# A change to a kernel

A Trainium2 kernel in Tile for eight cores. Each change is traced through the code before it is run; then its result is given, and at the end why.

## The kernel

This version passes the check below. Parts that the changes do not touch are left out, as marked.

~~~python
import concourse.bass as bass
import concourse.tile as tile
from concourse import mybir
from concourse.masks import make_identity
from concourse.libnrt import PhysicalAddress
from concourse.replica_groups import get_dma_mask_from_physical, logical_to_physical_core_id
BF = mybir.dt.bfloat16
F32 = mybir.dt.float32
ACT = mybir.ActivationFunctionType
ALU = mybir.AluOpType
AX = mybir.AxisListType
NEG = -1.0e30
EVERY = 16.5
CAP = 64
LIMIT = 0x42800000
def input_shard_spec():
    b = ("core_a", "core_b", "hbm")
    h, ab = "hbm", ("core_a", "core_b")
    return {"x": (b, None, None), "ctx_512": (b, None, None), "L0_attn_w_out": (None, b), "L0_attn_D": (b,),
            "L0_xattn_Wq": (h, ab), "L0_xattn_Wout": (h, ab), "L0_xattn_Wkv_expand": (b, None)}
def is_ap(x):
    return hasattr(x, "tensor") and hasattr(x, "free_size")
class Lane:
    def __init__(self, board, engine, kind):
        self.board, self.engine, self.kind, self.free = board, engine, kind, 0.0
    def __getattr__(self, name):
        f = getattr(self.engine, name)
        if name in ("dma_start", "remote_dma"):
            return f
        def call(*a, **k):
            aps = [x for x in list(a) + list(k.values()) if is_ap(x)]
            out = k["out"] if "out" in k else aps[0]
            self.board.note(self, name, out, [x for x in aps if x is not out], k)
            return f(*a, **k)
        return call
    def cost(self, name, out, ins, k):
        n = max(x.free_size() for x in [out] + ins)
        psum = any("PSUM" in str(x.space) for x in [out] + ins)
        half = all("bfloat16" in str(x.dtype) for x in [out] + ins)
        scal = sum(1 for x in ins if x.free_size() == 1 and n > 1)
        if self.kind == "act":
            return n / 1200.0 + (0.051 if psum else 0.093) + 0.093 * scal
        if self.kind == "pool":
            return 0.505 if k.get("op") == ALU.pow else n / 500.0 + 0.08 if name == "tensor_tensor" else n / 980.0 + 0.05
        fast = half and name in ("tensor_copy", "tensor_tensor", "tensor_scalar") and not (psum and name == "tensor_tensor")
        return n / (1920.0 if fast else 960.0) + 0.065 + 0.05 * scal
class Board:
    def __init__(self, pe):
        self.pe, self.now, self.keys, self.posted, self.ready, self.last, self.aside = pe, 0.0, {}, [], {}, 0.0, False
        self.slots, self.read, self.gate = [], {}, {}
    def note(self, lane, name, out, ins, k):
        start = max([lane.free] + [self.ready.get(x.tensor.name, 0.0) for x in ins])
        lane.free = start + lane.cost(name, out, ins, k)
        self.ready[out.tensor.name] = lane.free + 0.13
        for x in ins:
            self.read[x.tensor.name] = lane.free + 0.13
        if not self.aside:
            self.last = max(self.last, lane.free + 0.13)
    def slot(self, tile):
        name = tile.tensor.name
        if len(self.slots) == 8:
            old = min(self.slots, key=lambda n: self.read.get(n, 1e9))
            self.slots.remove(old)
            self.gate[name] = self.read.get(old, 0.0)
        self.slots.append(name)
    def step(self, o, ins, cost):
        self.now = max([self.now, self.gate.get(o.tensor.name, 0.0)] + [self.ready.get(x.tensor.name, 0.0) for x in ins]) + cost
        self.ready[o.tensor.name] = self.now + 0.13
    def matmul(self, o, lhsT, rhs, **kw):
        share = 4 if lhsT.shape[0] == 32 else 2 if o.shape[0] == 64 else 1
        self.step(o, [lhsT, rhs], max(o.free_size() * 0.000513 / share, 0.0265))
        self.pe.matmul(o, lhsT, rhs, **kw)
    def transpose(self, o, i, ident):
        self.step(o, [i], max(o.free_size() * 0.000513, 0.0265))
        self.pe.transpose(o, i, ident)
    def post(self, key):
        self.posted.append(key)
    def run(self, *chains):
        live = [[0.0, None, c] for c in chains]
        while live:
            best = None
            for c in live:
                if c[1] is not None:
                    if c[1] not in self.keys:
                        continue
                    c[0], c[1] = max(c[0], self.keys[c[1]]), None
                if best is None or max(c[0], self.now) < max(best[0], self.now):
                    best = c
            assert best is not None, [c[1] for c in live]
            self.now = self.last = max(self.now, best[0])
            try:
                y = next(best[2])
            except StopIteration:
                live.remove(best)
                y = None
            done = max(self.last, self.now)
            for key in self.posted:
                self.keys[key] = done
            self.posted = []
            if isinstance(y, tuple):
                if y[0] == "on":
                    best[1] = y[1]
                else:
                    best[0] = max(best[0], y[1])
            else:
                best[0] = done if y is None else self.now + y
def kernel(tc, ins, outs):
    nc = tc.nc
    out = outs[0]
    D = nc.sync
    T = Board(nc.tensor)
    V, S, G = Lane(T, nc.vector, "dve"), Lane(T, nc.scalar, "act"), Lane(T, nc.gpsimd, "pool")
    E = mybir.EngineType
    with tc.sbuf_pool(name="w", bufs=1) as wp, tc.sbuf_pool(name="a", bufs=1) as ap_, \
            tc.sbuf_pool(name="r", bufs=4) as rp, tc.psum_pool(name="ps", bufs=8) as pp, \
            tc.manual_schedule(engines={E.PE, E.Activation, E.DVE, E.SP, E.Pool}):
        def ps(shape, dtype=F32):
            t = pp.tile(shape, dtype, name="ps", tag="ps")
            T.slot(t[:])
            return t
        def evac(o, i):
            a, v = (e.free + e.cost("tensor_copy", o, [i], {}) for e in (S, V))
            if a < v:
                S.copy(o, i)
            else:
                V.tensor_copy(o, i)
        ident = wp.tile([128, 128], BF, name="ident")
        make_identity(nc, ident[:])
        x_sb = ap_.tile([128, 2, 512], BF, name="x_sb")
        D.dma_start(out=x_sb[:], in_=ins["x"][0].rearrange("(t p) c -> p t c", p=128))
        win_n = wp.tile([128, 16, 512], BF, name="win_n", tag="A")
        win_src = ins["L0_attn_w_in"].rearrange("(k p) c -> p k c", p=128)
        def load_win(q, i):
            q.dma_start(out=win_n[:, 2 * i:2 * i + 2, :], in_=win_src[:, 2 * i:2 * i + 2, :])
# ... lines 135 to 137 left out
        wo_s = wp.tile([128, 4, 128], BF, name="wo_s")
        D.dma_start(out=wo_s[:], in_=ins["L0_attn_w_out"].rearrange("(k p) d -> p k d", p=128))
        wq_s = wp.tile([128, 2, 128], BF, name="wq_s")
        S.dma_start(out=wq_s[:], in_=ins["L0_xattn_Wq"].rearrange("(k p) d -> p k d", p=128))
        wx_s = wp.tile([128, 2, 128], BF, name="wx_s")
        D.dma_start(out=wx_s[:], in_=ins["L0_xattn_Wout"].rearrange("(k p) d -> p k d", p=128))
        wkv_s = wp.tile([128, 128], BF, name="wkv_s")
        S.dma_start(out=wkv_s[:], in_=ins["L0_xattn_Wkv_expand"][:, :])
        for i in (5, 2, 3, 6, 7):
            load_win(D, i)
        dd = wp.tile([128, 1], BF, name="dd")
        G.dma_start(out=dd[:], in_=ins["L0_attn_D"].rearrange("(p k) -> p k", k=1), allow_slow_non_contiguous=True)
        cwr = wp.tile([8, 4 * 128], BF, name="cwr")
        G.dma_start(out=cwr[:], in_=ins["L0_attn_conv_w"].rearrange("(k p) o j -> k (p o j)", p=128))
        cbr = wp.tile([8, 128], BF, name="cbr")
        G.dma_start(out=cbr[:], in_=ins["L0_attn_conv_b"].rearrange("(k p) -> k p", p=128))
        ctx_sb = ap_.tile([128, 2, 128], BF, name="ctx_sb")
        D.dma_start(out=ctx_sb[:], in_=ins["ctx_512"][0].rearrange("(t p) c -> p t c", p=128))
        mine = wp.tile([128, 1152], BF, name="mine", tag="Q1")
        wr = wp.tile([128, 4, 8], BF, name="wr")
        D.dma_start(out=wr[:], in_=ins["L0_ffn_W_router"].rearrange("(k p) e -> p k e", p=128))
        turn = wp.tile([1, 8], BF, name="turn")
        def heavy_loads():
            D.dma_start(out=turn[:], in_=mine[0:1, 0:8])
            for o, i in heavy:
                D.dma_start(out=o, in_=i)
        heavy = []
        wsg = wp.tile([128, 4, 704], BF, name="wsg")
        heavy.append((wsg[:], ins["L0_ffn_Ws_gate"].rearrange("(k p) h -> p k h", p=128)))
        wsu = wp.tile([128, 4, 704], BF, name="wsu")
        heavy.append((wsu[:], ins["L0_ffn_Ws_up"].rearrange("(k p) h -> p k h", p=128)))
        wsd = wp.tile([128, 6, 512], BF, name="wsd")
# ... lines 170 to 172 left out
        weg = wp.tile([128, 4, 2816], BF, name="weg")
        weu = wp.tile([128, 4, 2816], BF, name="weu")
        wed = wp.tile([128, 8, 3, 512], BF, name="wed", tag="A")
# ... lines 176 to 184 left out
        mask = wp.tile([128, 4, 128], BF, name="mask")
        G.memset(mask[:], 0.0)
        G.affine_select(out=mask[:], in_=mask[:], compare_op=ALU.is_ge, fill=NEG, base=0, pattern=[[0, 4], [-1, 128]], channel_multiplier=1)
        tri = wp.tile([128, 128], BF, name="tri")
        G.memset(tri[:], 1.0)
        G.affine_select(out=tri[:], in_=tri[:], compare_op=ALU.is_ge, fill=0.0, base=0, pattern=[[1, 128]], channel_multiplier=-1)
        iota_f = wp.tile([128, CAP], F32, name="iota_f")
        G.iota(iota_f[:], pattern=[[1, CAP]], base=1, channel_multiplier=0, allow_small_or_imprecise_dtypes=True)
        iota = wp.tile([128, CAP], BF, name="iota")
        mhalf = wp.tile([128, 1], F32, name="mhalf")
        V.memset(mhalf[:], -0.5)
        every = wp.tile([128, 8, 1152], BF, name="every", tag="EV")
        xT = wp.tile([128, 4, 256], BF, name="xT", tag="XT")
# ... lines 198 to 219 left out
        cw = wp.tile([128, 4, 8], F32, name="cw")
        selb = wp.tile([8, 8, 128], BF, name="selb", tag="Q2")
        sel4 = wp.tile([128, 4, 128], BF, name="sel4")
        def taps():
            p = ps([128, 4, 8], BF)
            for j in range(4):
                T.transpose(p[:, j, :], cwr[:].rearrange("k (p j) -> k p j", j=4)[:, :, j], ident[0:8, 0:8])
            V.tensor_copy(cw[:], p[:])
            V.tensor_copy(selb[:], ident[0:8, 0:8].unsqueeze(2).broadcast_to([8, 8, 128]))
            G.tensor_copy(iota[:], iota_f[:])
            G.tensor_copy(sel4[:, :, :], ident[:, 0:4].unsqueeze(2).broadcast_to([128, 4, 128]))
            for r in range(1, 4):
                G.tensor_copy(sel4[32 * r:32 * r + 32, :, :], ident[32 * r:32 * r + 32, 32 * r:32 * r + 4].unsqueeze(2).broadcast_to([32, 4, 128]))
        diag = wp.tile([128, 8, 4, 128], BF, name="diag", tag="DG")
        def mkdiag(dt):
            for k in range(4):
                if k == 2:
                    S.activation(diag[:, dt, k, :], ident[:], ACT.Copy, scale=cw[:, k, dt:dt + 1])
                else:
                    (V if k < 2 else G).tensor_scalar(diag[:, dt, k, :], ident[:], cw[:, k, dt:dt + 1], None, op0=ALU.mult)
        winT = wp.tile([128, 4, 2048], BF, name="winT", tag="B")
        xi = [wp.tile([128, 8, 132], BF, name="xi%d" % t, tag="XI%d" % t) for t in range(2)]
        V.memset(xi[0][:, :, 0:4], 0.0)
        hT = [ap_.tile([128, 8, 128], BF, name="hT%d" % t) for t in range(2)]
        def win_T(i):
            p = ps([128, 4, 256], BF)
            for j in range(2):
                for c in range(4):
                    T.transpose(p[:, c, 128 * j:128 * j + 128], win_n[:, 2 * i + j, 128 * c:128 * c + 128], ident[:])
            evac(winT[:, :, 256 * i:256 * i + 256], p[:])
        def silu(z):
            w = rp.tile([128, 512], BF, name="w", tag="w", bufs=4)
            S.activation(w[:], z, ACT.Silu)
            return w
# ... lines 254 to 266 left out
        def mixer(t):
            ts_ = slice(128 * t, 128 * t + 128)
            sg = []
            for g in (0, 2, 1, 3):
                yield ("on", ("win", 2 * g))
                p = ps([128, 4, 128])
                for j in range(4):
                    if j == 2:
                        yield ("on", ("win", 2 * g + 1))
                    o = 512 * g + 128 * j
                    for c in range(4):
                        T.matmul(p[:, j, :], winT[:, c, o:o + 128], xT[:, c, ts_], start=(c == 0), stop=(c == 3))
                if g < 2:
                    if t == 1 and g == 0:
                        G.tensor_copy(xi[1][:, :, 0:4], xi[0][:, :, 128:132])
                    evac(xi[t][:, 4 * g:4 * g + 4, 4:132], p[:])
                    T.post(("xi", t, g))
                else:
                    sg.append(silu(p[:].rearrange("p a b -> p (a b)")))
            if t == 1:
                for i in range(4):
                    V.memset(wed[0:32, 2 * i:2 * i + 2, 2, :], 0.0)
            for g in range(2):
                yield ("on", ("xi", t, g))
                p = ps([128, 4, 128])
                T.matmul(p[:], cbr[:], selb[:, 4 * g:4 * g + 4, :], start=True, stop=False, skip_group_check=True)
                for j in range(4):
                    for k in range(4):
                        T.matmul(p[:, j, :], diag[:, 4 * g + j, k, :], xi[t][:, 4 * g + j, 1 + k:129 + k], start=False, stop=(k == 3), skip_group_check=True)
                sc = silu(p[:].rearrange("p a b -> p (a b)"))
                V.tensor_tensor(hT[t][:, 4 * g:4 * g + 4, :].rearrange("p a b -> p (a b)"), sc[:], sg[g][:], op=ALU.mult)
                T.post(("hT", t, g))
            yield 0.0
            yield ("on", ("hT", t, 0))
            yield ("at", EVERY)
            p = ps([128, 512])
            T.matmul(p[:], ident[:], x_sb[:, t, :], start=True, stop=False)
            for k in range(8):
                if k == 4:
                    yield ("on", ("hT", t, 1))
                T.matmul(p[:], hT[t][:, k, :], every[:, k, 0:512], start=False, stop=(k == 7))
            layernorm_split(p[:], x1h[:, t, :], x1l[:, t, :])
            if t == 1:
                warm = rp.tile([128, 1], F32, name="warm", bufs=1)
                S.activation(warm[:], mhalf[:], ACT.Exp)
            yield
        ctxT = ap_.tile([128, 256], BF, name="ctxT")
        kT = ap_.tile([128, 4, 256], BF, name="kT")
        va = ap_.tile([128, 2, 16, 33], BF, name="va")
        def ctx_kv():
            yield ("at", 7.5)
            p = ps([128, 2, 128], BF)
            for t in range(2):
                T.transpose(p[:, t, :], ctx_sb[:, t, :], ident[:])
            evac(ctxT[:], p[:].rearrange("p a b -> p (a b)"))
            yield ("at", EVERY)
            for i in range(2):
                p = ps([128, 2, 256])
                for j in range(2):
                    T.matmul(p[:, j, :], every[:, 2 * i + j, 1024:1152], ctxT[:], start=True, stop=True)
                evac(kT[:, 2 * i:2 * i + 2, :], p[:])
            V.memset(va[:, :, :, 32:33], 1.0)
            for t in range(2):
                p = ps([128, 16, 32])
                T.matmul(p[:].rearrange("p a b -> p (a b)"), ctxT[:, 128 * t:128 * t + 128], every[:, 4:8, 1024:1152], start=True, stop=True)
                evac(va[:, t, :, 0:32], p[:])
            T.post("kv")
        def ln_stats(v):
            st = rp.tile([128, 6], F32, name="st")
            V.bn_stats(st[:], v)
            mv = rp.tile([128, 2], F32, name="mv")
            V.bn_aggr(mv[:], st[:])
            rs = rp.tile([128, 1], F32, name="rs")
            V.tensor_scalar(rs[:], mv[:, 1:2], 1e-5, None, op0=ALU.add)
            G.tensor_tensor(rs[:], rs[:], mhalf[:], op=ALU.pow)
            return mv, rs
        def layernorm_split(v, hi, lo):
            mv, rs = ln_stats(v)
            V.tensor_scalar(hi, v, mv[:, 0:1], rs[:], op0=ALU.subtract, op1=ALU.mult)
            T.aside = True
            nb = rp.tile([128, 1], F32, name="nb")
            V.scalar_tensor_tensor(nb[:], mv[:, 0:1], -1.0, rs[:], op0=ALU.mult, op1=ALU.mult)
            y32 = rp.tile([128, 512], F32, name="y32", bufs=2)
            S.activation(y32[:], v, ACT.Identity, bias=nb[:], scale=rs[:])
            G.tensor_tensor(lo, y32[:], hi, op=ALU.subtract)
            T.aside = False
        def transpose_act(dst, src):
            p = ps([128, 4, 128], BF)
            for c in range(4):
                T.transpose(p[:, c, :], src[:, 128 * c:128 * c + 128], ident[:])
            evac(dst, p[:])
        x1h = ap_.tile([128, 2, 512], BF, name="x1h")
        x1l = ap_.tile([128, 2, 512], BF, name="x1l")
        x1T = ap_.tile([128, 2, 4, 128], BF, name="x1T")
        x2h = ap_.tile([128, 2, 512], BF, name="x2h")
        x2l = ap_.tile([128, 2, 512], BF, name="x2l")
        x2T = ap_.tile([128, 2, 4, 128], BF, name="x2T")
        x2lT = wp.tile([128, 2, 4, 128], BF, name="x2lT", tag="XT")
        pTb = wp.tile([128, 2, 16, 128], BF, name="pTb", tag="DG")
        pTa = wp.tile([128, 16, 128], BF, name="pTa", tag="C")
        isd = 1.0 / (32.0 ** 0.5)
        def attention(t):
# ... lines 369 to 372 left out
            qT = rp.tile([128, 4, 128], BF, name="qT", bufs=2)
# ... lines 374 to 378 left out
            yield
            yield ("on", "kv")
            nm = rp.tile([128, 4, 32], BF, name="nm", bufs=2)
            V.memset(nm[:], 0.0)
            for t0 in range(0, 4, tp):
                banks = [ps([128, tp, nk]) for r in range(4)]
                for r in range(4):
                    T.matmul(banks[r][:, :, nk - 128:nk], ident[:], mask[:, 0:tp, :], start=True, stop=False, skip_group_check=True)
                for j in range(tp):
                    for r in range(4):
                        rr = slice(32 * r, 32 * r + 32)
                        T.matmul(banks[r][:, j, :], qT[rr, t0 + j, :], kT[rr, t0 + j, 0:nk], start=False, stop=(j == tp - 1), skip_group_check=True)
                for r in range(4):
                    V.tensor_reduce(nm[:, r, t0:t0 + tp], banks[r][:], axis=AX.X, op=ALU.max, negate=True)
                yield None if t0 + tp == 4 else 0.0
            p = ps([128, 128], BF)
            T.transpose(p[:], nm[:].rearrange("p a b -> p (a b)"), ident[:])
            nmT = rp.tile([128, 128], BF, name="nmT", bufs=2)
            evac(nmT[:], p[:])
            pT = [pTa[:]] if t == 0 else [pTb[:, 0], pTb[:, 1]]
            for kt in range(t + 1):
                yield None if kt == 0 else 0.0
                ks = slice(128 * kt, 128 * kt + 128)
                banks = [ps([128, 4, 128]) for r in range(4)]
                for j in range(4):
                    for r in range(4):
                        rr = slice(32 * r, 32 * r + 32)
                        T.matmul(banks[r][:, j, :], kT[rr, j, ks], qT[rr, j, :], start=(j == 0), stop=False, skip_group_check=True)
                for j in range(4):
                    for r in range(4):
                        rr = slice(32 * r, 32 * r + 32)
                        T.matmul(banks[r][:, j, :], sel4[rr, j, :], nmT[rr, :], start=False, stop=(j == 3), skip_group_check=True)
                for r in range(4):
                    pr = pT[kt][:, 4 * r:4 * r + 4, :]
                    S.activation(pr, banks[r][:], ACT.Exp, scale=isd)
                    if kt == t:
                        G.affine_select(out=pr, in_=pr, compare_op=ALU.is_ge, fill=0.0, base=0, pattern=[[0, 4], [1, 128]], channel_multiplier=-1)
            yield
            po = [ps([128, 8, 33]), ps([128, 8, 33])]
            for h in [4 * j + r for i in range(2) for r in range(4) for j in (2 * i, 2 * i + 1)]:
                r, j = h % 4, h // 4
                for kt in range(t + 1):
                    T.matmul(po[h // 8][:, h % 8, :], pT[kt][:, 4 * r + j, :], va[:, kt, h, :], start=(kt == 0 and h in (0, 8)), stop=(kt == t), skip_group_check=True)
            o_n = rp.tile([128, 16, 32], BF, name="o_n", bufs=2)
            rc = rp.tile([128, 16], F32, name="rc")
            for i, q in enumerate(po):
                V.reciprocal(rc[:, 8 * i:8 * i + 8], q[:, :, 32])
                V.tensor_tensor(o_n[:, 8 * i:8 * i + 8, :], q[:, :, 0:32], rc[:, 8 * i:8 * i + 8].unsqueeze(2).broadcast_to([128, 8, 32]), op=ALU.mult)
            yield
            oT = rp.tile([128, 4, 128], BF, name="oT", bufs=2)
            transpose_act(oT[:], o_n[:].rearrange("p a b -> p (a b)"))
            yield
            p = ps([128, 512])
            T.matmul(p[:], ident[:], x1h[:, t, :], start=True, stop=False)
            T.matmul(p[:], ident[:], x1l[:, t, :], start=False, stop=False)
            for c in range(4):
                T.matmul(p[:], oT[:, c, :], every[:, 2 * c:2 * c + 2, 768:1024], start=False, stop=(c == 3))
            layernorm_split(p[:], x2h[:, t, :], x2l[:, t, :])
            yield
            transpose_act(x2T[:, t], x2h[:, t, :])
            T.post(("x2T", t))
            yield
            yield ("at", T.ready[x2l[:].tensor.name])
            transpose_act(x2lT[:, t], x2l[:, t, :])
            yield
        most = rp.tile([1, 1], F32, name="most", bufs=1)
        def router(t, st):
            p = ps([128, 8])
            for c in range(4):
                T.matmul(p[:], x2T[:, t, c, :], wr[:, c, :], start=(c == 0), stop=False)
            for c in range(4):
                T.matmul(p[:], x2lT[:, t, c, :], wr[:, c, :], start=False, stop=(c == 3))
            lg = rp.tile([128, 8], F32, name="lg")
            V.tensor_copy(lg[:], p[:])
            m8 = rp.tile([128, 8], F32, name="m8")
            V.max(m8[:], lg[:])
            mk = rp.tile([128, 8], BF, name="mk%d" % t, bufs=1)
            V.tensor_scalar(mk[:], lg[:], m8[:, 1:2], None, op0=ALU.is_ge)
            T.aside = True
            ex = rp.tile([128, 8], F32, name="ex")
            V.tensor_scalar(ex[:], lg[:], m8[:, 0:1], None, op0=ALU.subtract)
            sm = rp.tile([128, 1], F32, name="sm")
# ... lines 461 to 465 left out
            pos = rp.tile([128, 8], BF, name="pos%d" % t, bufs=1)
            V.tensor_tensor(pos[:], p[:], mk[:], op=ALU.mult)
            P = rp.tile([128, 8, CAP], BF, name="P", bufs=2)
# ... lines 469 to 471 left out
            cmb = rp.tile([128, 8], BF, name="cmb%d" % t, bufs=1)
            V.scalar_tensor_tensor(cmb[:], ex[:], sm[:], mk[:], op0=ALU.mult, op1=ALU.mult)
            Pc = rp.tile([128, 8, CAP], BF, name="Pc", bufs=2)
            G.tensor_tensor(Pc[:], P[:], cmb[:].unsqueeze(2).broadcast_to([128, 8, CAP]), op=ALU.mult)
            T.aside = False
            st["P"], st["Pc"], st["mk"], st["pos"], st["cmb"] = P, Pc, mk, pos, cmb
            T.post(("P", t))
            yield 0.0
            if t == 1:
                p = ps([1, 16])
                T.matmul(p[:, 0:8], tri[:, 127:128], s0["mk"][:], start=True, stop=False, skip_group_check=True)
                T.matmul(p[:, 8:16], tri[:, 127:128], mk[:], start=False, stop=True, skip_group_check=True)
                T.aside = True
                V.tensor_reduce(most[:], p[:], axis=AX.X, op=ALU.max)
                T.aside = False
                T.post("most")
            yield
        def second_pass(acc):
            v, a, g, pe = nc.vector, nc.scalar, nc.gpsimd, nc.tensor
            scr = wp.tile([128, 8, 1152], BF, name="scr", tag="EV")
            flat = scr[:].rearrange("p a b -> p (a b)")
            def part(o, n):
                return flat[:, o:o + n]
            def bank(shape, dtype=F32):
                return pp.tile(shape, dtype, name="ps", tag="ps")
            f3 = "p a b c -> p (a b c)"
            for t, st in enumerate((s0, s1)):
                P = part(0, 8 * CAP).rearrange("p (e s) -> p e s", s=CAP)
                Pc = part(8 * CAP, 8 * CAP).rearrange("p (e s) -> p e s", s=CAP)
                PcT = part(16 * CAP, 512).rearrange("p (i q) -> p i q", q=128)
                Xg = part(1536, 2048).rearrange("p (c s) -> p c s", c=4)
                hr = part(3584, 1536).rearrange("p (e k s) -> p e k s", e=8, k=3)
                Y = part(5120, 2048).rearrange("p (i c) -> p i c", c=512)
                late = rp.tile([128, 8], BF, name="late")
                v.tensor_scalar(late[:], st["pos"][:], float(-CAP), None, op0=ALU.add)
                v.tensor_tensor(P, iota[:].unsqueeze(1).broadcast_to([128, 8, CAP]), late[:].unsqueeze(2).broadcast_to([128, 8, CAP]), op=ALU.is_equal)
                g.tensor_tensor(Pc, P, st["cmb"][:].unsqueeze(2).broadcast_to([128, 8, CAP]), op=ALU.mult)
                for c in range(4):
                    p = bank([128, 8 * CAP])
                    pe.matmul(p[:], x2h[:, t, 128 * c:128 * c + 128], P.rearrange("p e s -> p (e s)"), start=True, stop=True)
                    v.tensor_copy(Xg[:, c, :], p[:])
                p = bank([128, 4, 128], BF)
                for c in range(4):
                    pe.transpose(p[:, c, :], Pc.rearrange("p e s -> p (e s)")[:, 128 * c:128 * c + 128], ident[:])
                v.tensor_copy(PcT, p[:])
                for i in range(4):
                    pg, pu = bank([128, 2, 3, CAP]), bank([128, 2, 3, CAP])
                    for w, p in ((weg, pg), (weu, pu)):
                        for j in range(2):
                            e = 2 * i + j
                            for k in range(3):
                                o = 352 * e + min(128 * k, 224)
                                for c in range(4):
                                    pe.matmul(p[:, j, k, :], w[:, c, o:o + 128], Xg[:, c, CAP * e:CAP * e + CAP], start=(c == 0), stop=(c == 3))
                    th = rp.tile([128, 384], F32, name="th", tag="th", bufs=2)
                    a.activation(th[:], pg[:].rearrange(f3), ACT.Tanh, scale=0.5)
                    w = rp.tile([128, 384], BF, name="w", tag="w", bufs=4)
                    v.scalar_tensor_tensor(w[:], th[:], 1.0, pg[:].rearrange(f3), op0=ALU.add, op1=ALU.mult)
                    v.scalar_tensor_tensor(hr[:, 2 * i:2 * i + 2].rearrange(f3), w[:], 0.5, pu[:].rearrange(f3), op0=ALU.mult, op1=ALU.mult)
                for i in range(4):
                    p = bank([128, 512])
                    for k in range(3):
                        for j in range(2):
                            pe.matmul(p[64 * j:64 * j + 64, :], hr[:, 2 * i + j, k, :], wed[:, 2 * i + j, k, :], start=(k == 0), stop=(k == 2), skip_group_check=True)
                    a.copy(Y[:, i, :], p[:])
                for i in range(4):
                    pe.matmul(acc[t][:], PcT[:, i, :], Y[:, i, :], start=False, stop=False, skip_group_check=True)
        def silu_mul(dst, pg, pu, n):
            th = rp.tile([128, n], F32, name="th", tag="th", bufs=2)
            S.activation(th[:], pg, ACT.Tanh, scale=0.5)
            w = rp.tile([128, n], BF, name="w", tag="w", bufs=4)
            V.scalar_tensor_tensor(w[:], th[:], 1.0, pg, op0=ALU.add, op1=ALU.mult)
            V.scalar_tensor_tensor(dst, w[:], 0.5, pu, op0=ALU.mult, op1=ALU.mult)
        def shared(t, st):
            yield ("on", ("x2T", t))
            hs = hs_all[:, t]
            st["hs"] = hs
            for g in range(2):
                pg, pu = ps([128, 3, 128]), ps([128, 3, 128])
                for w, p in ((wsg, pg), (wsu, pu)):
                    for j in range(3):
                        o = min(128 * (3 * g + j), 576)
                        for c in range(4):
                            T.matmul(p[:, j, :], w[:, c, o:o + 128], x2T[:, t, c, :], start=(c == 0), stop=(c == 3))
                    yield 0.0
                silu_mul(hs[:, 3 * g:3 * g + 3, :].rearrange("p a b -> p (a b)"), pg[:].rearrange("p a b -> p (a b)"), pu[:].rearrange("p a b -> p (a b)"), 384)
            T.post(("hs", t))
        def experts(t, st):
            P, Pc = st["P"], st["Pc"]
            Xg = wp.tile([128, 4, 8 * CAP], BF, name="Xg", tag="SG")
            for c in range(4):
                p = ps([128, 8 * CAP])
                T.matmul(p[:], x2h[:, t, 128 * c:128 * c + 128], P[:].rearrange("p e s -> p (e s)"), start=True, stop=True)
                evac(Xg[:, c, :], p[:])
            T.post(("Xg", t))
            yield 0.0
            PcT = rp.tile([128, 4, 128], BF, name="PcT", bufs=1)
            transpose_act(PcT[:], Pc[:].rearrange("p e s -> p (e s)"))
            yield ("on", ("Xg", t))
            hr = wp.tile([128, 8, 3, CAP], BF, name="hr", tag="Q1")
            for i in range(4):
                pg, pu = ps([128, 2, 3, CAP]), ps([128, 2, 3, CAP])
                for w, p in ((weg, pg), (weu, pu)):
                    for j in range(2):
                        e = 2 * i + j
                        yield ("at", 21.5 + 2.3 * e)
                        for k in range(3):
                            o = 352 * e + min(128 * k, 224)
                            for c in range(4):
                                T.matmul(p[:, j, k, :], w[:, c, o:o + 128], Xg[:, c, CAP * e:CAP * e + CAP], start=(c == 0), stop=(c == 3))
                f = "p a b c -> p (a b c)"
                silu_mul(hr[:, 2 * i:2 * i + 2].rearrange(f), pg[:].rearrange(f), pu[:].rearrange(f), 384)
                T.post(("hr", t, i))
                yield 0.0
            Y = wp.tile([128, 4, 512], BF, name="Y", tag="XI0")
            for i in range(4):
                yield ("on", ("hr", t, i))
                yield ("at", 42.5 if i < 2 else 46.5)
                p = ps([128, 512])
                for k in range(3):
                    for j in range(2):
                        T.matmul(p[64 * j:64 * j + 64, :], hr[:, 2 * i + j, k, :], wed[:, 2 * i + j, k, :], start=(k == 0), stop=(k == 2), skip_group_check=True)
                evac(Y[:, i, :], p[:])
                T.post(("Y", t))
            yield 0.0
            yield ("on", ("hs", t))
            hs = st["hs"]
            if t == 0:
                yield ("on", "most")
                tc.mark_branch_hint_location("late", 0, engines=[E.PE, E.Activation, E.DVE, E.Pool])
                for q, s in enumerate((s0, s1)):
                    s["acc"] = ps([128, 512])
                    T.matmul(s["acc"][:], ident[:], x2h[:, q, :], start=True, stop=False, skip_group_check=True)
            p = st["acc"]
            for k in range(6):
                T.matmul(p[:], hs[:, k, :], wsd[:, k, :], start=False, stop=False, skip_group_check=True)
            T.post(("acc", t))
            if t == 0:
                n = nc.values_load(most[:].bitcast(mybir.dt.int32), engines=[E.PE, E.Activation, E.DVE, E.Pool], min_val=0, max_val=0x43000000,
                                   skip_runtime_bounds_check_because="a count of at most 128 tokens as float32 bits")
                with tc.If(n > LIMIT, preferred_fallthrough_block=True, label="late"):
                    second_pass([s0["acc"], s1["acc"]])
            yield 0.0
            yield ("on", ("Y", t))
            for i in range(4):
                T.matmul(p[:], PcT[:, i, :], Y[:, i, :], start=False, stop=(i == 3), skip_group_check=True)
            mv, rs = ln_stats(p[:])
            y = ap_.tile([128, 512], BF, name="y%d" % t)
            V.tensor_scalar(y[:], p[:], mv[:, 0:1], rs[:], op0=ALU.subtract, op1=ALU.mult)
            st["y"] = y
            yield
        def gather_all(t, y):
            ev = wp.tile([128, 8, 512], BF, name="ev%d" % t, tag="B")
            with tc.collective(replica_groups=[list(range(8))], shared_outs=[ev[:]], sems=1) as cc:
                cc.remote_dma_broadcast_einops(ev[:], y[:], remote_sem=cc.sems[0], repeat="R p f -> S p R f")
                cc.wait_inc(cc.sems[0], 16, acquire=[ev[:]])
            for r in range(0, 8, 4):
                (S if r and t else D).dma_start(out=out[r:r + 4, 128 * t:128 * t + 128, :].rearrange("r p c -> p r c"), in_=ev[:, r:r + 4, :])
        hs_all = wp.tile([128, 2, 6, 128], BF, name="hs", tag="Q2")
        s0, s1 = {}, {}
        def front(t, st):
            yield from mixer(t)
            yield from attention(t)
            yield from router(t, st)
        def back(t, st):
            yield ("on", ("P", t))
            yield from experts(t, st)
            if t == 0:
                gather_all(0, st["y"])
# ... lines 641 to 643 left out
~~~

## The check

Each version is built for the chip and then run in the instruction-level simulator with its race detector on. The run must end, and the outputs must be finite and agree with the reference within bounds. A version can fail by a data race, a semaphore race, a deadlock, NaN or inf, wrong values, a read of memory that it has not written, or a refusal by the build. The simulator fills memory that was never written with NaN and refuses most reads of bytes that still belong to an earlier tile. Tile gives a tile its slot at its first write; tiles of one tag take their slots in the order in which the code first writes them, while other ready work may be reordered; a deadlock over slots is found when the kernel is built.

## Change 1, to the kernel above

~~~diff
--- before.py
+++ after.py
@@ -75,33 +75,38 @@
         self.pe.transpose(o, i, ident)
     def post(self, key):
         self.posted.append(key)
+    def at(self, *xs):
+        return "side", max([x if isinstance(x, float) else self.ready.get(x.tensor.name, 0.0) for x in xs])
+    def spawn(self, chain):
+        self.live.append([0.0, None, chain, True])
     def run(self, *chains):
-        live = [[0.0, None, c] for c in chains]
+        live = self.live = [[0.0, None, c, False] for c in chains]
         while live:
-            best = None
             for c in live:
-                if c[1] is not None:
-                    if c[1] not in self.keys:
-                        continue
+                if c[1] in self.keys:
                     c[0], c[1] = max(c[0], self.keys[c[1]]), None
-                if best is None or max(c[0], self.now) < max(best[0], self.now):
-                    best = c
-            assert best is not None, [c[1] for c in live]
-            self.now = self.last = max(self.now, best[0])
+            can = [c for c in live if c[1] is None]
+            assert can, [c[1] for c in live]
+            side = [c for c in can if c[3] and c[0] <= self.now]
+            best = min(side, key=lambda c: c[0]) if side else min(can, key=lambda c: max(c[0], self.now))
+            if not side:
+                self.now = max(self.now, best[0])
+            self.last = best[0]
             try:
                 y = next(best[2])
             except StopIteration:
                 live.remove(best)
                 y = None
-            done = max(self.last, self.now)
+            done = max(self.last, best[0] if best[3] else self.now)
             for key in self.posted:
                 self.keys[key] = done
             self.posted = []
+            best[3] = False
             if isinstance(y, tuple):
                 if y[0] == "on":
                     best[1] = y[1]
                 else:
-                    best[0] = max(best[0], y[1])
+                    best[0], best[3] = max(best[0], y[1]), y[0] == "side"
             else:
                 best[0] = done if y is None else self.now + y
 def kernel(tc, ins, outs):
@@ -285,7 +290,7 @@
                     sg.append(silu(p[:].rearrange("p a b -> p (a b)")))
             if t == 1:
                 for i in range(4):
-                    V.memset(wed[0:32, 2 * i:2 * i + 2, 2, :], 0.0)
+                    G.memset(wed[0:32, 2 * i:2 * i + 2, 2, :], 0.0)
             for g in range(2):
                 yield ("on", ("xi", t, g))
                 p = ps([128, 4, 128])
@@ -296,6 +301,9 @@
                 sc = silu(p[:].rearrange("p a b -> p (a b)"))
                 V.tensor_tensor(hT[t][:, 4 * g:4 * g + 4, :].rearrange("p a b -> p (a b)"), sc[:], sg[g][:], op=ALU.mult)
                 T.post(("hT", t, g))
+            if t == 1:
+                warm = rp.tile([128, 1], F32, name="warm", bufs=1)
+                S.activation(warm[:], mhalf[:], ACT.Exp)
             yield 0.0
             yield ("on", ("hT", t, 0))
             yield ("at", EVERY)
@@ -305,11 +313,7 @@
                 if k == 4:
                     yield ("on", ("hT", t, 1))
                 T.matmul(p[:], hT[t][:, k, :], every[:, k, 0:512], start=False, stop=(k == 7))
-            layernorm_split(p[:], x1h[:, t, :], x1l[:, t, :])
-            if t == 1:
-                warm = rp.tile([128, 1], F32, name="warm", bufs=1)
-                S.activation(warm[:], mhalf[:], ACT.Exp)
-            yield
+            yield from layernorm_split(p[:], x1h[:, t, :], x1l[:, t, :], ("x1l", t))
         ctxT = ap_.tile([128, 256], BF, name="ctxT")
         kT = ap_.tile([128, 4, 256], BF, name="kT")
         va = ap_.tile([128, 2, 16, 33], BF, name="va")
@@ -340,16 +344,23 @@
             V.tensor_scalar(rs[:], mv[:, 1:2], 1e-5, None, op0=ALU.add)
             G.tensor_tensor(rs[:], rs[:], mhalf[:], op=ALU.pow)
             return mv, rs
-        def layernorm_split(v, hi, lo):
+        def layernorm_split(v, hi, lo, key):
+            yield T.at(v)
             mv, rs = ln_stats(v)
+            yield T.at(rs[:])
             V.tensor_scalar(hi, v, mv[:, 0:1], rs[:], op0=ALU.subtract, op1=ALU.mult)
-            T.aside = True
+            done = V.free + 0.13
             nb = rp.tile([128, 1], F32, name="nb")
             V.scalar_tensor_tensor(nb[:], mv[:, 0:1], -1.0, rs[:], op0=ALU.mult, op1=ALU.mult)
-            y32 = rp.tile([128, 512], F32, name="y32", bufs=2)
-            S.activation(y32[:], v, ACT.Identity, bias=nb[:], scale=rs[:])
-            G.tensor_tensor(lo, y32[:], hi, op=ALU.subtract)
-            T.aside = False
+            def rest():
+                yield T.at(nb[:])
+                y32 = rp.tile([128, 512], F32, name="y32", bufs=2)
+                S.activation(y32[:], v, ACT.Identity, bias=nb[:], scale=rs[:])
+                yield T.at(y32[:])
+                G.tensor_tensor(lo, y32[:], hi, op=ALU.subtract)
+                T.post(key)
+            T.spawn(rest())
+            yield ("at", done)
         def transpose_act(dst, src):
             p = ps([128, 4, 128], BF)
             for c in range(4):
@@ -389,6 +400,7 @@
                         rr = slice(32 * r, 32 * r + 32)
                         T.matmul(banks[r][:, j, :], qT[rr, t0 + j, :], kT[rr, t0 + j, 0:nk], start=False, stop=(j == tp - 1), skip_group_check=True)
                 for r in range(4):
+                    yield T.at(banks[r][:], V.free)
                     V.tensor_reduce(nm[:, r, t0:t0 + tp], banks[r][:], axis=AX.X, op=ALU.max, negate=True)
                 yield None if t0 + tp == 4 else 0.0
             p = ps([128, 128], BF)
@@ -397,7 +409,7 @@
             evac(nmT[:], p[:])
             pT = [pTa[:]] if t == 0 else [pTb[:, 0], pTb[:, 1]]
             for kt in range(t + 1):
-                yield None if kt == 0 else 0.0
+                yield 0.0
                 ks = slice(128 * kt, 128 * kt + 128)
                 banks = [ps([128, 4, 128]) for r in range(4)]
                 for j in range(4):
@@ -408,12 +420,21 @@
                     for r in range(4):
                         rr = slice(32 * r, 32 * r + 32)
                         T.matmul(banks[r][:, j, :], sel4[rr, j, :], nmT[rr, :], start=False, stop=(j == 3), skip_group_check=True)
+                def causal(r, pr, when):
+                    yield ("side", when)
+                    if max(V.free, when) + 0.4 < max(G.free, when) + 0.6:
+                        V.tensor_tensor(pr, pr, tri[:].unsqueeze(1).broadcast_to([128, 4, 128]), op=ALU.mult)
+                    else:
+                        G.affine_select(out=pr, in_=pr, compare_op=ALU.is_ge, fill=0.0, base=0, pattern=[[0, 4], [1, 128]], channel_multiplier=-1)
+                    T.post(("causal", t, r))
                 for r in range(4):
+                    yield T.at(banks[r][:], S.free)
                     pr = pT[kt][:, 4 * r:4 * r + 4, :]
                     S.activation(pr, banks[r][:], ACT.Exp, scale=isd)
                     if kt == t:
-                        G.affine_select(out=pr, in_=pr, compare_op=ALU.is_ge, fill=0.0, base=0, pattern=[[0, 4], [1, 128]], channel_multiplier=-1)
-            yield
+                        T.spawn(causal(r, pr, S.free + 0.13))
+            for r in range(4):
+                yield ("on", ("causal", t, r))
             po = [ps([128, 8, 33]), ps([128, 8, 33])]
             for h in [4 * j + r for i in range(2) for r in range(4) for j in (2 * i, 2 * i + 1)]:
                 r, j = h % 4, h // 4
@@ -422,23 +443,24 @@
             o_n = rp.tile([128, 16, 32], BF, name="o_n", bufs=2)
             rc = rp.tile([128, 16], F32, name="rc")
             for i, q in enumerate(po):
+                yield T.at(q[:])
                 V.reciprocal(rc[:, 8 * i:8 * i + 8], q[:, :, 32])
                 V.tensor_tensor(o_n[:, 8 * i:8 * i + 8, :], q[:, :, 0:32], rc[:, 8 * i:8 * i + 8].unsqueeze(2).broadcast_to([128, 8, 32]), op=ALU.mult)
             yield
             oT = rp.tile([128, 4, 128], BF, name="oT", bufs=2)
             transpose_act(oT[:], o_n[:].rearrange("p a b -> p (a b)"))
             yield
+            yield ("on", ("x1l", t))
             p = ps([128, 512])
             T.matmul(p[:], ident[:], x1h[:, t, :], start=True, stop=False)
             T.matmul(p[:], ident[:], x1l[:, t, :], start=False, stop=False)
             for c in range(4):
                 T.matmul(p[:], oT[:, c, :], every[:, 2 * c:2 * c + 2, 768:1024], start=False, stop=(c == 3))
-            layernorm_split(p[:], x2h[:, t, :], x2l[:, t, :])
-            yield
+            yield from layernorm_split(p[:], x2h[:, t, :], x2l[:, t, :], ("x2l", t))
             transpose_act(x2T[:, t], x2h[:, t, :])
             T.post(("x2T", t))
             yield
-            yield ("at", T.ready[x2l[:].tensor.name])
+            yield ("on", ("x2l", t))
             transpose_act(x2lT[:, t], x2l[:, t, :])
             yield
         most = rp.tile([1, 1], F32, name="most", bufs=1)
@@ -486,14 +508,15 @@
                 T.aside = False
                 T.post("most")
             yield
-        def second_pass(acc):
+        def second_pass(acc, scr, banks):
             v, a, g, pe = nc.vector, nc.scalar, nc.gpsimd, nc.tensor
-            scr = wp.tile([128, 8, 1152], BF, name="scr", tag="EV")
             flat = scr[:].rearrange("p a b -> p (a b)")
             def part(o, n):
                 return flat[:, o:o + n]
-            def bank(shape, dtype=F32):
-                return pp.tile(shape, dtype, name="ps", tag="ps")
+            turns = [0]
+            def bank():
+                turns[0] += 1
+                return banks[turns[0] % 2]
             f3 = "p a b c -> p (a b c)"
             for t, st in enumerate((s0, s1)):
                 P = part(0, 8 * CAP).rearrange("p (e s) -> p e s", s=CAP)
@@ -502,20 +525,20 @@
                 Xg = part(1536, 2048).rearrange("p (c s) -> p c s", c=4)
                 hr = part(3584, 1536).rearrange("p (e k s) -> p e k s", e=8, k=3)
                 Y = part(5120, 2048).rearrange("p (i c) -> p i c", c=512)
-                late = rp.tile([128, 8], BF, name="late")
-                v.tensor_scalar(late[:], st["pos"][:], float(-CAP), None, op0=ALU.add)
-                v.tensor_tensor(P, iota[:].unsqueeze(1).broadcast_to([128, 8, CAP]), late[:].unsqueeze(2).broadcast_to([128, 8, CAP]), op=ALU.is_equal)
+                late = part(7168, 8)
+                v.tensor_scalar(late, st["pos"][:], float(-CAP), None, op0=ALU.add)
+                v.tensor_tensor(P, iota[:].unsqueeze(1).broadcast_to([128, 8, CAP]), late.unsqueeze(2).broadcast_to([128, 8, CAP]), op=ALU.is_equal)
                 g.tensor_tensor(Pc, P, st["cmb"][:].unsqueeze(2).broadcast_to([128, 8, CAP]), op=ALU.mult)
                 for c in range(4):
-                    p = bank([128, 8 * CAP])
+                    p = bank()
                     pe.matmul(p[:], x2h[:, t, 128 * c:128 * c + 128], P.rearrange("p e s -> p (e s)"), start=True, stop=True)
                     v.tensor_copy(Xg[:, c, :], p[:])
-                p = bank([128, 4, 128], BF)
+                p = bank()[:, 0:256].bitcast(BF)
                 for c in range(4):
-                    pe.transpose(p[:, c, :], Pc.rearrange("p e s -> p (e s)")[:, 128 * c:128 * c + 128], ident[:])
-                v.tensor_copy(PcT, p[:])
+                    pe.transpose(p[:, 128 * c:128 * c + 128], Pc.rearrange("p e s -> p (e s)")[:, 128 * c:128 * c + 128], ident[:])
+                v.tensor_copy(PcT.rearrange("p i q -> p (i q)"), p)
                 for i in range(4):
-                    pg, pu = bank([128, 2, 3, CAP]), bank([128, 2, 3, CAP])
+                    pg, pu = [b[:, 0:6 * CAP].rearrange("p (a b c) -> p a b c", a=2, b=3) for b in banks]
                     for w, p in ((weg, pg), (weu, pu)):
                         for j in range(2):
                             e = 2 * i + j
@@ -523,25 +546,30 @@
                                 o = 352 * e + min(128 * k, 224)
                                 for c in range(4):
                                     pe.matmul(p[:, j, k, :], w[:, c, o:o + 128], Xg[:, c, CAP * e:CAP * e + CAP], start=(c == 0), stop=(c == 3))
-                    th = rp.tile([128, 384], F32, name="th", tag="th", bufs=2)
-                    a.activation(th[:], pg[:].rearrange(f3), ACT.Tanh, scale=0.5)
-                    w = rp.tile([128, 384], BF, name="w", tag="w", bufs=4)
-                    v.scalar_tensor_tensor(w[:], th[:], 1.0, pg[:].rearrange(f3), op0=ALU.add, op1=ALU.mult)
-                    v.scalar_tensor_tensor(hr[:, 2 * i:2 * i + 2].rearrange(f3), w[:], 0.5, pu[:].rearrange(f3), op0=ALU.mult, op1=ALU.mult)
+                    th, w = part(7176, 768).bitcast(F32), part(7944, 384)
+                    a.activation(th, pg.rearrange(f3), ACT.Tanh, scale=0.5)
+                    v.scalar_tensor_tensor(w, th, 1.0, pg.rearrange(f3), op0=ALU.add, op1=ALU.mult)
+                    v.scalar_tensor_tensor(hr[:, 2 * i:2 * i + 2].rearrange(f3), w, 0.5, pu.rearrange(f3), op0=ALU.mult, op1=ALU.mult)
                 for i in range(4):
-                    p = bank([128, 512])
+                    p = bank()
                     for k in range(3):
                         for j in range(2):
                             pe.matmul(p[64 * j:64 * j + 64, :], hr[:, 2 * i + j, k, :], wed[:, 2 * i + j, k, :], start=(k == 0), stop=(k == 2), skip_group_check=True)
                     a.copy(Y[:, i, :], p[:])
                 for i in range(4):
                     pe.matmul(acc[t][:], PcT[:, i, :], Y[:, i, :], start=False, stop=False, skip_group_check=True)
-        def silu_mul(dst, pg, pu, n):
-            th = rp.tile([128, n], F32, name="th", tag="th", bufs=2)
-            S.activation(th[:], pg, ACT.Tanh, scale=0.5)
-            w = rp.tile([128, n], BF, name="w", tag="w", bufs=4)
-            V.scalar_tensor_tensor(w[:], th[:], 1.0, pg, op0=ALU.add, op1=ALU.mult)
-            V.scalar_tensor_tensor(dst, w[:], 0.5, pu, op0=ALU.mult, op1=ALU.mult)
+        def silu_mul(dst, pg, pu, n, key):
+            def chain():
+                yield T.at(pg, S.free)
+                th = rp.tile([128, n], F32, name="th", tag="th", bufs=2)
+                S.activation(th[:], pg, ACT.Tanh, scale=0.5)
+                yield T.at(th[:], V.free)
+                w = rp.tile([128, n], BF, name="w", tag="w", bufs=4)
+                V.scalar_tensor_tensor(w[:], th[:], 1.0, pg, op0=ALU.add, op1=ALU.mult)
+                yield T.at(w[:], pu)
+                V.scalar_tensor_tensor(dst, w[:], 0.5, pu, op0=ALU.mult, op1=ALU.mult)
+                T.post(key)
+            T.spawn(chain())
         def shared(t, st):
             yield ("on", ("x2T", t))
             hs = hs_all[:, t]
@@ -554,8 +582,7 @@
                         for c in range(4):
                             T.matmul(p[:, j, :], w[:, c, o:o + 128], x2T[:, t, c, :], start=(c == 0), stop=(c == 3))
                     yield 0.0
-                silu_mul(hs[:, 3 * g:3 * g + 3, :].rearrange("p a b -> p (a b)"), pg[:].rearrange("p a b -> p (a b)"), pu[:].rearrange("p a b -> p (a b)"), 384)
-            T.post(("hs", t))
+                silu_mul(hs[:, 3 * g:3 * g + 3, :].rearrange("p a b -> p (a b)"), pg[:].rearrange("p a b -> p (a b)"), pu[:].rearrange("p a b -> p (a b)"), 384, ("hs", t, g))
         def experts(t, st):
             P, Pc = st["P"], st["Pc"]
             Xg = wp.tile([128, 4, 8 * CAP], BF, name="Xg", tag="SG")
@@ -580,8 +607,7 @@
                             for c in range(4):
                                 T.matmul(p[:, j, k, :], w[:, c, o:o + 128], Xg[:, c, CAP * e:CAP * e + CAP], start=(c == 0), stop=(c == 3))
                 f = "p a b c -> p (a b c)"
-                silu_mul(hr[:, 2 * i:2 * i + 2].rearrange(f), pg[:].rearrange(f), pu[:].rearrange(f), 384)
-                T.post(("hr", t, i))
+                silu_mul(hr[:, 2 * i:2 * i + 2].rearrange(f), pg[:].rearrange(f), pu[:].rearrange(f), 384, ("hr", t, i))
                 yield 0.0
             Y = wp.tile([128, 4, 512], BF, name="Y", tag="XI0")
             for i in range(4):
@@ -594,7 +620,8 @@
                 evac(Y[:, i, :], p[:])
                 T.post(("Y", t))
             yield 0.0
-            yield ("on", ("hs", t))
+            yield ("on", ("hs", t, 0))
+            yield ("on", ("hs", t, 1))
             hs = st["hs"]
             if t == 0:
                 yield ("on", "most")
@@ -607,15 +634,19 @@
                 T.matmul(p[:], hs[:, k, :], wsd[:, k, :], start=False, stop=False, skip_group_check=True)
             T.post(("acc", t))
             if t == 0:
+                scr = wp.tile([128, 8, 1152], BF, name="scr", tag="EV")
+                spare = [ps([128, 512]) for i in range(2)]
                 n = nc.values_load(most[:].bitcast(mybir.dt.int32), engines=[E.PE, E.Activation, E.DVE, E.Pool], min_val=0, max_val=0x43000000,
                                    skip_runtime_bounds_check_because="a count of at most 128 tokens as float32 bits")
                 with tc.If(n > LIMIT, preferred_fallthrough_block=True, label="late"):
-                    second_pass([s0["acc"], s1["acc"]])
+                    second_pass([s0["acc"], s1["acc"]], scr, spare)
             yield 0.0
             yield ("on", ("Y", t))
             for i in range(4):
                 T.matmul(p[:], PcT[:, i, :], Y[:, i, :], start=False, stop=(i == 3), skip_group_check=True)
+            yield T.at(p[:])
             mv, rs = ln_stats(p[:])
+            yield T.at(rs[:])
             y = ap_.tile([128, 512], BF, name="y%d" % t)
             V.tensor_scalar(y[:], p[:], mv[:, 0:1], rs[:], op0=ALU.subtract, op1=ALU.mult)
             st["y"] = y
~~~

### Trace

1. The diff in order:
   - `Board`: `at`, `spawn`, a fourth flag per chain, a rewritten `run`.
   - The `wed[0:32, ...]` memset (tag A) goes from `V` to `G`.
   - The `warm` Exp comes before the mixer's output matmuls.
   - `layernorm_split` becomes a generator with a spawned `rest`, with keys `("x1l", t)` and `("x2l", t)`.
   - Attention: yields before each reduce, Exp and reciprocal; `causal` is a spawned chain using `tri` on `V` or `affine_select` on `G`.
   - `second_pass`: `scr` (tag EV) and two `ps` banks come from outside; `late`, `th`, `w` become slices of `scr`.
   - `silu_mul` becomes a spawned chain posting a key.
   - `shared` and `experts`: keys `("hs", t, g)` and `("hr", t, i)`; yields around the last statistics.

2. `run`. First trip: all chains have key None and flag False, so `side` is empty and the earliest chain runs. A spawned chain enters as `[0.0, None, chain, True]`, and 0.0 <= `self.now`, so it is taken next. Its `T.at` yield sets the due time and flag True. When a chain ends, `live.remove(best)` matches its own generator. `spawn` appends during `next`, outside any iteration over `live`. Can the assertion fire? Every printed new key has a poster: `rest` posts x1l and x2l, `causal` posts four per t, `chain` posts hs and hr. None of those chains waits on a key itself. The wait cannot starve there.

3. Types in `at`: arguments are access patterns (`v`, `rs[:]`, `banks[r][:]`, `pg`, `pu`) or `V.free` and `S.free`. Both start at 0.0 and grow by floats, so `isinstance(x, float)` sorts them correctly.

4. Memset on Pool. `wed` is SBUF, so Pool may write it. Partitions 0 to 31, two experts, chunk 2: four trips cover experts 0 to 7, as before. It stands after the last `("on", ("win", 2 * g + 1))` of t=1, the win transposes being the visible readers of tag A. The DMAs filling `wed` are among omitted lines; the tile dependency follows bytes, not the engine's name.

5. `warm` reads `mhalf`, written near the top by `V.memset`. It only moves earlier, and its output has no printed reader.

6. `layernorm_split`. `hi` is written before the generator returns, so the transposes of `x2h` are traced later. `lo` is traced in `rest`. Who reads `lo` first? `x1l` is read after `yield ("on", ("x1l", t))`; `x2l` after its key. Both keys are posted after the `G.tensor_tensor`. The bank of `v` is still read by `S.activation` in `rest`; that reader is an accessor, so the slot is not given away before it. `y32` has two slots: the x2 call of a token tile follows that tile's x1l key, so the third `y32` finds a traced reader for the earlier one of its own tile.

7. `causal`. `tri` is ones with `[[1, 128]]` and multiplier -1: 1 where q - p >= 0. The `affine_select` on `pr` has `[[0, 4], [1, 128]]` and multiplier -1, the same predicate. Shapes are [128,4,128], in bf16 SBUF. Does multiplying differ from selecting? Only if the Exp gave inf, since inf times 0 is NaN. The row maximum excludes masked keys, so a masked score may exceed it; overflow needs an excess of about 88 after the scale 1/sqrt(32). Queries come from layer-normalised rows, and such an excess is improbable, though the weights' sizes are not printed. The arguments `r, pr, when` are bound at the call. For t=1, kt=0 is left unmasked and its Exps are traced in the same chain before the `po` matmuls; kt=1 posts all four keys. The `po` matmuls wait for them.

8. `second_pass` slices. `late` is 7168..7176, `th` 7176..7944 (384 fp32, byte 14352, a multiple of 4), `w` 7944..8328, below 9216. `Y` ends at 5120 + 2048 = 7168. There is no overlap. The transpose bank: 256 fp32 columns viewed as bf16 give 512, c=3 taking 384..512. Unit-step runs of 128 at 256-byte starts meet the Trainium skill's PSUM page on 2-byte transposes. `pg` and `pu` use 384 fp32 of 512. First trip `turns` is 1, giving `banks[1]`; reuse orders against earlier readers through the tile. Each complete `start`/`stop` group is inside one bank, and the open `acc` groups sit in other banks, so no `first_mm` clears them.

9. Slots at the `If`. `scr` is first written inside; `every` was last read in attention, and "most" is posted after router 1, which follows attention 1. Tag EV is free of later readers there. The banks: two `acc` plus two `spare` leave four for tiles whose readers are traced after the `If`. Pending `silu_mul` chains hold two each. The old body would also have wanted `th` and `w` slots from tags that pending chains now hold; slices of `scr` remove that claim. More than four pending banks would need three unfinished `silu_mul` chains; their due times are close to `S.free` and `V.free`, and PE time passes with each group of 24 matmul calls.

10. Slots elsewhere: can the deferral make a cycle? A ninth bank is written while eight have untraced readers, followed at once by `evac` of the ninth on the engine owing a reader. That requires a deep backlog of V or S. Attention holds four banks per round, two token tiles could hold eight. Overdue side chains are taken before any other chain, so the readers are traced at the running chain's next yield after `now` reaches their due time; a cycle likely needs `V.free` or `S.free` to run ahead by several banks of matmuls. `th` has two slots: a third Tanh traced before the first `V` reader stalls S, and only a V instruction needing later S output, ahead of that reader, would close a loop. Due-time order makes this unlikely but not excluded. `w` is written and read on V: its reader is due 0.13 after the write, so five live ones do not accumulate.

11. `hs` and `hr`. `hs` groups 0 and 1 fill 3 chunks each; the 6 matmuls follow both keys. Trip i=0 of the Y loop reads `hr` experts 0 and 1 after key `("hr", t, 0)`, trip 3 reads 6 and 7 after `("hr", t, 3)`. `hr` of t=1 reuses Q1; the order of the two `back` chains is partly omitted and the verdict does not lean on it.

12. Weighing. Every moved read found its key or its place in the same chain, and the slices and shapes add up. The riskiest new access is the `th`/bank pair held across yields by the spawned `silu_mul`; the line that mostly closes it is `side = [c for c in can if c[3] and c[0] <= self.now]`, which traces overdue readers first. The residual fault would be a slot deadlock at the build, possible rather than certain. The forecast is a pass.

Verdict before the run: it passes the check (chance of passing: 66 in 100).

### Result

The version passed the check.

## Why change 1 passed

A near version deadlocked:

~~~text
concourse.bass_interp.DeadlockException: Deadlock detected!
Tile ps_1545 (needed by I-1539, BassTileConditionalBlock from kernel.py::639) is waiting for a slot of tag 'ps' (without tag= or offset=, a tile's tag is its name) of pool 'ps' (bufs=8); only 4 of that tag's slots are held (by ps_1431, ps_1478, ps_1523, ps_1525), but this control-flow block can't start until as many are free as its body uses.
If the tiles on a line above must be live at the same time, raise bufs= for their tag or give some of them another tag.
[cut]
~~~

From that version to this one:

~~~diff
--- before.py
+++ after.py
@@ -509,12 +509,13 @@
                 T.post("most")
             yield
-        def second_pass(acc):
+        def second_pass(acc, scr, banks):
             v, a, g, pe = nc.vector, nc.scalar, nc.gpsimd, nc.tensor
-            scr = wp.tile([128, 8, 1152], BF, name="scr", tag="EV")
             flat = scr[:].rearrange("p a b -> p (a b)")
             def part(o, n):
                 return flat[:, o:o + n]
-            def bank(shape, dtype=F32):
-                return pp.tile(shape, dtype, name="ps", tag="ps")
+            turns = [0]
+            def bank():
+                turns[0] += 1
+                return banks[turns[0] % 2]
             f3 = "p a b c -> p (a b c)"
             for t, st in enumerate((s0, s1)):
@@ -525,18 +526,18 @@
                 hr = part(3584, 1536).rearrange("p (e k s) -> p e k s", e=8, k=3)
                 Y = part(5120, 2048).rearrange("p (i c) -> p i c", c=512)
-                late = rp.tile([128, 8], BF, name="late")
-                v.tensor_scalar(late[:], st["pos"][:], float(-CAP), None, op0=ALU.add)
-                v.tensor_tensor(P, iota[:].unsqueeze(1).broadcast_to([128, 8, CAP]), late[:].unsqueeze(2).broadcast_to([128, 8, CAP]), op=ALU.is_equal)
+                late = part(7168, 8)
+                v.tensor_scalar(late, st["pos"][:], float(-CAP), None, op0=ALU.add)
+                v.tensor_tensor(P, iota[:].unsqueeze(1).broadcast_to([128, 8, CAP]), late.unsqueeze(2).broadcast_to([128, 8, CAP]), op=ALU.is_equal)
                 g.tensor_tensor(Pc, P, st["cmb"][:].unsqueeze(2).broadcast_to([128, 8, CAP]), op=ALU.mult)
                 for c in range(4):
-                    p = bank([128, 8 * CAP])
+                    p = bank()
                     pe.matmul(p[:], x2h[:, t, 128 * c:128 * c + 128], P.rearrange("p e s -> p (e s)"), start=True, stop=True)
                     v.tensor_copy(Xg[:, c, :], p[:])
-                p = bank([128, 4, 128], BF)
+                p = bank()[:, 0:256].bitcast(BF)
                 for c in range(4):
-                    pe.transpose(p[:, c, :], Pc.rearrange("p e s -> p (e s)")[:, 128 * c:128 * c + 128], ident[:])
-                v.tensor_copy(PcT, p[:])
+                    pe.transpose(p[:, 128 * c:128 * c + 128], Pc.rearrange("p e s -> p (e s)")[:, 128 * c:128 * c + 128], ident[:])
+                v.tensor_copy(PcT.rearrange("p i q -> p (i q)"), p)
                 for i in range(4):
-                    pg, pu = bank([128, 2, 3, CAP]), bank([128, 2, 3, CAP])
+                    pg, pu = [b[:, 0:6 * CAP].rearrange("p (a b c) -> p a b c", a=2, b=3) for b in banks]
                     for w, p in ((weg, pg), (weu, pu)):
                         for j in range(2):
@@ -546,11 +547,10 @@
                                 for c in range(4):
                                     pe.matmul(p[:, j, k, :], w[:, c, o:o + 128], Xg[:, c, CAP * e:CAP * e + CAP], start=(c == 0), stop=(c == 3))
-                    th = rp.tile([128, 384], F32, name="th", tag="th", bufs=2)
-                    a.activation(th[:], pg[:].rearrange(f3), ACT.Tanh, scale=0.5)
-                    w = rp.tile([128, 384], BF, name="w", tag="w", bufs=4)
-                    v.scalar_tensor_tensor(w[:], th[:], 1.0, pg[:].rearrange(f3), op0=ALU.add, op1=ALU.mult)
-                    v.scalar_tensor_tensor(hr[:, 2 * i:2 * i + 2].rearrange(f3), w[:], 0.5, pu[:].rearrange(f3), op0=ALU.mult, op1=ALU.mult)
+                    th, w = part(7176, 768).bitcast(F32), part(7944, 384)
+                    a.activation(th, pg.rearrange(f3), ACT.Tanh, scale=0.5)
+                    v.scalar_tensor_tensor(w, th, 1.0, pg.rearrange(f3), op0=ALU.add, op1=ALU.mult)
+                    v.scalar_tensor_tensor(hr[:, 2 * i:2 * i + 2].rearrange(f3), w, 0.5, pu.rearrange(f3), op0=ALU.mult, op1=ALU.mult)
                 for i in range(4):
-                    p = bank([128, 512])
+                    p = bank()
                     for k in range(3):
                         for j in range(2):
@@ -635,8 +635,10 @@
             T.post(("acc", t))
             if t == 0:
+                scr = wp.tile([128, 8, 1152], BF, name="scr", tag="EV")
+                spare = [ps([128, 512]) for i in range(2)]
                 n = nc.values_load(most[:].bitcast(mybir.dt.int32), engines=[E.PE, E.Activation, E.DVE, E.Pool], min_val=0, max_val=0x43000000,
                                    skip_runtime_bounds_check_because="a count of at most 128 tokens as float32 bits")
                 with tc.If(n > LIMIT, preferred_fallthrough_block=True, label="late"):
-                    second_pass([s0["acc"], s1["acc"]])
+                    second_pass([s0["acc"], s1["acc"]], scr, spare)
             yield 0.0
             yield ("on", ("Y", t))
~~~

The place most likely to break was the conditional inside `experts(0)`. Per the message, a control-flow block can't start until as many slots of a tag are free as its body uses. In the near version, `second_pass` made a new tile at every `bank(...)` call under tag `ps`. With 4 of the 8 held, 4 were free and the body used more, so the build reported a deadlock.

The two `acc` tiles are certainly among those that stay live past the block, since `T.matmul(p[:], PcT[:, i, :], Y[:, i, :], ...)` comes later. They are likely `ps_1523` and `ps_1525`. `ps_1431` and `ps_1478` are likely two banks whose readers come later in the code, such as banks of deferred `silu_mul` chains; their numbers stand too far apart for a pair that one line makes.

What keeps it right is `spare = [ps([128, 512]) for i in range(2)]` with `return banks[turns[0] % 2]`. Besides the two `acc`, which are already held, the body now needs at most two `ps` tiles, and four held plus two is 6 of 8. `late`, `th` and `w` became disjoint slices of `scr`, so the body claims no `rp` slots either. In the kernel before the change, the inner banks also stood in the body; there `silu_mul` issued its readers at once, so fewer banks likely stayed held.

On a chip. No chip run of this version is shown, and a pass in the simulator leaves that open.

The trace in hindsight. The forecast was right, with the decisive risk only partly closed. Step 9 came nearest: it counted two `acc` plus two `spare` against eight and credited the slices for `th` and `w`, but lacked the message's rule that the block needs its body's slots free before it starts.

Step 9 is false in "would need three unfinished `silu_mul` chains". Part-filled pairs in `shared` and `experts` also hold up to two banks each across their yields; one such pair and two chains can make 6, more than four. Its "hold two each" is only an upper bound: a chain's `pg` has its last reader in the first `scalar_tensor_tensor`, after which only `pu` is held.

Step 12 put the main risk on the spawned `silu_mul` and its overdue-first line, not on the `If`. The pass settles step 10's slot doubt and step 7's inf doubt for the inputs run. Steps 4, 7 and 11 touched left-out lines.

To carry over. When readers are deferred past a Tile `If`, count for each tag the tiles still held there that the body does not use plus all slots that the body uses against `bufs`, because the block starts only when the slots that its body still lacks are free.
